# A change to a kernel

A Trainium2 kernel in raw Bass. Each change is traced through the code before it is run; then its result is given, and at the end why.

## The inputs

The reference program's inputs, by name, type and shape:

~~~text
x: float32 [4, 512, 128]
ctx_1024: float32 [4, 77, 128]
L0_ffn_gate_w: float32 [128, 8]
L0_ffn_bias: float32 [8]
L0_ffn_up_w: float32 [8, 128, 512]
L0_ffn_up_b: float32 [8, 512]
L0_ffn_down_w: float32 [8, 512, 128]
L0_ffn_down_b: float32 [8, 128]
L0_ffn_sw_up: float32 [128, 512]
L0_ffn_sb_up: float32 [512]
L0_ffn_sw_down: float32 [512, 128]
L0_ffn_sb_down: float32 [128]
~~~

## The kernel

This version passes the check below. Parts that the changes do not touch are left out, as marked.

~~~python
from contextlib import ExitStack
import concourse.bass as bass
from concourse import mybir
F32 = mybir.dt.float32
F16 = mybir.dt.float16
BF16 = mybir.dt.bfloat16
U32 = mybir.dt.uint32
ALU = mybir.AluOpType
ACT = mybir.ActivationFunctionType
AX_X = mybir.AxisListType.X
P = 128
B, S, H = 4, 512, 128
SMALL = 77
TILES = B * S // P
TPB = S // P
BLOCKS = 16
W = S // BLOCKS
STEPS = SMALL + BLOCKS - 1
LANES = B * BLOCKS
DIST_BOUNDS = 0, 4, 16, 40, STEPS
PAIRS = 2 * (W + 1)
SHIP_BOUNDS = 0, 40, 62, 86, STEPS
PER = 3
QS = -(-(SMALL + 1) // PER)
ABOVE = PER * QS - SMALL
GROUP = 32
READ_BOUNDS = 0, *((s - BLOCKS + ABOVE + 1) // PER for s in SHIP_BOUNDS[2:-1]), QS
LOW = 4 * S
LAG = 14
TERMS = 3
POOL_TILES = 0, 2, 2, 1
PAD = BLOCKS - 1
PITCH = B * S
DRAM_ROWS = SMALL + 2 * PAD + (B - 1) * BLOCKS
CHOICE_PITCH = 2 * PITCH
D_PIECES = 11
BIG = 1e30
EPS = 1e-5
E, TOP = 8, 2
I = 4 * H
NCH = I // P
SLOTS = 2
Y_SLOTS = 4
HALVES = 2
ET = 2 * P
PARTS = ET // P
TILES_EACH = B * S // ET
EXPERT_TILES = (TOP * B * S + E * (ET - 1)) // ET
WSCALE = 256.0
OUT_SCALE = 0.1
def build(nc, x, ctx_in, gate_w, gate_b, up_w, up_b, down_w, down_b, sw_up, sb_up, sw_down, sb_down, out):
    with ExitStack() as stack:
        def sb(name, shape, dt=F32):
            return stack.enter_context(nc.sbuf_tensor(name, shape, dt))
        def sem(name):
            return stack.enter_context(nc.semaphore(name))
        banks = [stack.enter_context(nc.psum_tensor(f"bank{i}", [P, 512], F32)) for i in range(8)]
# ... lines 58 to 77 left out
        ident = sb("ident", [P, P])
# ... lines 79 to 97 left out
        x2 = sb("x2", [P, TILES, H])
        def piece(n):
            return arena_d[:, n * I:(n + 1) * I] if n < D_PIECES else arena_g[:, (n - D_PIECES) * I:(n - D_PIECES + 1) * I]
        exits = arena_b[:, 0:PER * S].bitcast(F16).rearrange("p (k s) -> p k s", k=PER)
        def halves(arena, first, n=1):
            return arena[:, first * S // 2:(first + n) * S // 2].bitcast(F16)
        targets = [halves(arena_b, 2 * PER + k) for k in range(PER)]
# ... lines 105 to 137 left out
        met = sb("met", [P, TILES, E])
# ... lines 139 to 161 left out
        yT_lo = arena_a[:, TILES * P // 2:TILES * P].bitcast(F16)
        by_token = arena_b[:, 0:TILES * H], arena_c[:, 0:TILES * H]
        accT = arena_d[:, 0:B * S]
        gatesT = ysqT[0:E + 1, :, :].rearrange("e b s -> e (b s)")
        def within(arena, start, shape, dt=F32):
            n = 1
            for m in shape:
                n *= m
            n = n // 2 if dt == F16 else n
            view = arena[:, start:start + n]
            view = view.bitcast(F16) if dt == F16 else view
            names = " ".join("abc"[:len(shape)])
            sizes = dict(zip("abc", shape))
            return view.rearrange(f"p ({names}) -> p {names}", **sizes), start + n
        x_flat = x_sb[:].rearrange("p n d -> p (n d)")
        total, at = within(x_flat, 0, (2, TPB, H))
        result, at = within(x_flat, at, (2, TPB, H))
        hid, at = within(arena_f, 0, (SLOTS, HALVES, I * PARTS // HALVES))
        hid_hi, at = within(arena_d, TILES * H, (SLOTS, HALVES, I * PARTS // HALVES), F16)
        shared_hi = [within(arena_b, b * NCH * S // 2, (NCH, S), F16)[0] for b in range(B - 1)]
        shared_hi.append(within(arena_f, 2 * B * S, (NCH, S), F16)[0])
        y_row, at = within(arena_d, at, (Y_SLOTS, PARTS, H))
        xT_hi, at = within(arena_d, at, (SLOTS, ET), F16)
        S_LAST = at
        xT_lo, at = within(arena_a, TILES * P, (SLOTS, ET), F16)
        hid_lo, at = within(arena_g, 0, (SLOTS, HALVES, I * PARTS // HALVES), F16)
        shared_g, at = within(arena_g, at, (2, S))
        shared_lo = []
        for b in range(B - 1):
            half, at = within(arena_g, at, (NCH, S), F16)
            shared_lo.append(half)
        shared_lo.append(within(arena_d, S_LAST, (NCH, S), F16)[0])
        x_row, at = within(arena_g, at, (SLOTS, PARTS, H + 2))
        row_and_place2, at = within(arena_c, 0, (TILES, H + 2))
        weight = row_and_place[:, :, H + 1], row_and_place2[:, :, H + 1]
        padding = sb("padding", [P, H + 2])
        result_weight = sb("result_weight", [P, EXPERT_TILES * PARTS])
        result_place = sb("result_place", [P, EXPERT_TILES * PARTS], U32)
        peak = sb("peak", [P, B, TPB])
        peak_eps = sb("peak_eps", [P, B, TPB])
        inv_peak = sb("inv_peak", [P, B, TPB])
        dist_dram = nc.dram_tensor("dist_dram", (DRAM_ROWS, PITCH), F32, kind="Internal")
        choice_dram = nc.dram_tensor("choice_dram", (DRAM_ROWS, CHOICE_PITCH), F16, kind="Internal")
        sorted_dram = nc.dram_tensor("sorted_dram", (EXPERT_TILES * ET, H + 2), F32, kind="Internal")
        expert_dram = nc.dram_tensor("expert_dram", (TOP * B * S, H), F32, kind="Internal")
# ... lines 207 to 296 left out
        xT_hi_ready = sem("xT_hi_ready")
        xT_ready = sem("xT_ready")
        up_done = sem("up_done")
        gelu_done = sem("gelu_done")
        hid_hi_ready = sem("hid_hi_ready")
        hid_ready = sem("hid_ready")
        y_done = sem("y_done")
        y_row_ready = sem("y_row_ready")
        y_row_out = [sem(f"y_row_out{k}") for k in range(Y_SLOTS)]
        s_up_done = sem("s_up_done")
        s_gelu_done = sem("s_gelu_done")
        s_hi_ready = sem("s_hi_ready")
        s_hid_ready = sem("s_hid_ready")
        s_down_done = sem("s_down_done")
        accT_ready = sem("accT_ready")
        acc_in_psum = sem("acc_in_psum")
        by_token_in = [sem(f"by_token_in{b}") for b in range(B)]
        pair_ready = sem("pair_ready")
        tail = sem("tail")
        total_ready = sem("total_ready")
        peak_ready = sem("peak_ready")
        result_ready = sem("result_ready")
        scaled_by_act = sem("scaled_by_act")
        result_by_pool = sem("result_by_pool")
        out_done = [sem(f"out_done{i}") for i in range(2)]
        x_tiles = x.rearrange("b (n p) d -> b p n d", p=P)
        out_tiles = out.rearrange("b (n p) d -> b p n d", p=P)
        UP_BANK = 0
        XT_BANKS = 4, 7
        S_DOWN_BANKS = 7, 5
        S_UP_BANKS = 6, 3
        Y_BANKS = 5, 6
        SPLIT_BANKS = 5, 6
        WALK_BANK = 4
        TERM_BANKS = 7, 4
        BOUNDS_BANK = 7
        def batch_tiles(b):
            return slice(b * TPB, (b + 1) * TPB)
        def group_list(g):
            return list(range(g * TPB, (g + 1) * TPB))
        def skewed(dram, s0, s1):
            return bass.AP(tensor=dram, offset=(PAD + s0 - (BLOCKS - 1)) * PITCH + B * S - W,
                           ap=[[PITCH - W, LANES], [PITCH, s1 - s0], [1, W]])
        def matrix_rows(dram, r0, r1, b0=0, b1=B, c0=0, c1=S):
            return bass.AP(tensor=dram, offset=(PAD + r0 + BLOCKS * b0) * PITCH + (B - 1 - b0) * S + c0,
                           ap=[[PITCH, r1 - r0], [BLOCKS * PITCH - S, b1 - b0], [1, c1 - c0]])
        def tiles_of_yT(v, g):
            return v.rearrange("p (t c) -> p t c", c=P)[:, batch_tiles(g), :]
        def skewed_choice(s0, s1):
            return bass.AP(tensor=choice_dram, offset=(PAD + s0 - (BLOCKS - 1)) * CHOICE_PITCH + CHOICE_PITCH - 2 * W,
                           ap=[[CHOICE_PITCH - 2 * W, LANES], [CHOICE_PITCH, s1 - s0], [1, 2 * W]])
        def choice_rows(b, q0, q1):
            return bass.AP(tensor=choice_dram,
                           offset=(PAD + PER * q0 - ABOVE + BLOCKS * b) * CHOICE_PITCH + (B - 1 - b) * 2 * S,
                           ap=[[PER * CHOICE_PITCH, q1 - q0], [CHOICE_PITCH, PER], [1, 2 * S]])
        above_first = bass.AP(tensor=choice_dram, offset=(PAD - ABOVE) * CHOICE_PITCH + (B - 1) * 2 * S,
                              ap=[[BLOCKS * CHOICE_PITCH - 2 * S, B], [CHOICE_PITCH, ABOVE], [1, 2 * S]])
        def read_rows(engine, k, batches):
            q0, q1 = READ_BOUNDS[k - 1], READ_BOUNDS[k]
            for b in batches:
                engine.dma_start(row_plane[b * GROUP + q0:b * GROUP + q1, :].rearrange("q (t c) -> q t c", t=PER),
                                 choice_rows(b, q0, q1)).then_inc(rows_in, 16)
        def summed(n):
            return banks[n // TPB][:, n % TPB * H:(n % TPB + 1) * H]
        def walk(engine, b, meet):
            at, kept, word = [slice(0, 1)], 0, slice(0, 1)
            for n in range(1, QS):
                q = QS - n
                bits = engine.value_load(exits[b * GROUP + q:b * GROUP + q + 1, 0, word].bitcast(mybir.dt.uint16))
                column = bits & (2 * S - 2)
                word = bass.ds(column, 1)
                at.append(bass.ds(column, 1))
                if n >= LAG:
                    if n == LAG:
                        engine.wait_ge(part_exits_ready, PER - 1)
                    last = meet(QS - 1 - kept, at[kept])
                    kept += 1
            while kept < QS:
                last = meet(QS - 1 - kept, at[kept])
                kept += 1
            return last
        block = stack.enter_context(nc.Block())
        @block.sync
        def _(sp):
            for b in range(B):
                sp.dma_start(x_sb[:, batch_tiles(b), :], x_tiles[b]).then_inc(x_in[b], 16)
            sp.wait_ge(big_ready, 1)
            for r0 in (-PAD, SMALL):
# ... lines 385 to 413 left out
            def ship(k):
                s0, s1 = SHIP_BOUNDS[k], SHIP_BOUNDS[k + 1]
                sp.wait_ge(compared, s1)
                sp.dma_start(skewed_choice(s0, s1), choice[:, s0:s1].rearrange("l s a w -> l s (a w)")
                             ).then_inc(choice_out[k], 16)
# ... lines 419 to 425 left out
            for k in (2, 3):
                sp.wait_ge(choice_out[k], 16)
                read_rows(sp, k, range(B // 2))
            def load(j, k):
                rows = sorted_dram.ap()[j * ET:(j + 1) * ET, :].rearrange("(p n) d -> p n d", n=PARTS)
                sp.dma_start(x_row[:, k], rows).then_inc(x_row_in[k], 16)
            sp.wait_ge(scattered, 16 * TOP * TILES)
            for k in range(SLOTS):
                load(k, k)
            for j in range(SLOTS, EXPERT_TILES):
                sp.wait_ge(xT_in_psum, j - SLOTS + 1)
                sp.wait_ge(place_kept, j - SLOTS + 1)
                load(j, j % SLOTS)
            for k in range(Y_SLOTS):
                sp.wait_ge(y_row_out[k], 16 * PARTS * len(range(k, EXPERT_TILES, Y_SLOTS)))
            for b in range(B):
                for k in range(TOP):
                    first = k * B * S + b * S
                    sp.dma_start(by_token[k][:, b * S:(b + 1) * S].rearrange("p (n d) -> p n d", d=H),
                                 expert_dram.ap()[first:first + S, :].rearrange("(n p) d -> p n d", p=P)
                                 ).then_inc(by_token_in[b], 16)
            for b in range(B):
                sp.wait_ge(result_ready, b + 1)
                if sum(POOL_TILES[:b + 1]):
                    sp.wait_ge(result_by_pool, sum(POOL_TILES[:b + 1]))
                sp.dma_start(out_tiles[b], result[:, b % 2, :, :]).then_inc(out_done[b % 2], 16)
            for i in range(2):
                sp.wait_ge(out_done[i], 16 * B // 2)
        @block.gpsimd
        def _(pool):
            pool.memset(ident[:], 0.0).then_inc(pool_step, 1)
            pool.memset(ones[:], 1.0)
            pool.memset(eps[:], EPS)
            pool.wait_ge(pool_step, 1)
            pool.affine_select(out=ident[:], in_=ident[:], compare_op=ALU.not_equal, fill=1.0, base=0,
                               pattern=[[-1, P]], channel_multiplier=1).then_inc(const_ready, 1)
            pool.memset(big[:], BIG).then_inc(big_ready, 1)
            pool.memset(best[:, :, 0], BIG)
            pool.memset(cost[:, 0, :], BIG)
            pool.memset(ends[:], 0.0).then_inc(pool_step, 1)
            pool.wait_ge(pool_step, 2)
            pool.affine_select(out=ends[:], in_=ends[:], compare_op=ALU.not_equal, fill=1.0, base=1 - BLOCKS,
                               pattern=[[-BLOCKS, B]], channel_multiplier=1).then_inc(pads_ready, 1)
# ... lines 469 to 484 left out
            pool.tensor_tensor(own_q[:, 0:2], own_q[:, 0:2], own_q[:, 2:4], ALU.add)
            pool.tensor_tensor(own_row[:, 0:2], own_row[:, 0:2], own_row[:, 2:4], ALU.add).then_inc(pool_step, 1)
            pool.wait_ge(pool_step, 5)
            pool.tensor_tensor(own_q[:, 0], own_q[:, 0], own_q[:, 1], ALU.add)
            pool.tensor_tensor(own_row[:, 0], own_row[:, 0], own_row[:, 1], ALU.add).then_inc(walk_const_ready, 1)
            pool.memset(same_token[:], 1.0)
            pool.memset(gates[:, :, E], WSCALE)
# ... lines 492 to 501 left out
            pool.iota(tile_no[:], pattern=[[1, EXPERT_TILES]], base=0, channel_multiplier=0,
                      allow_small_or_imprecise_dtypes=True).then_inc(pool_step, 1)
            pool.wait_ge(pool_step, 6)
            pool.memset(carry_on[:, :, 0], 0.0)
# ... lines 506 to 518 left out
            def meet(q, column):
                group = slice(GROUP, 2 * GROUP)
                return pool.tensor_copy(met_at[group, q, :].unsqueeze(2), exits[group, :, column])
# ... lines 522 to 525 left out
            pool.iota(row_and_place2[:, :, H], pattern=[[P, TILES]], base=B * S, channel_multiplier=1,
                      allow_small_or_imprecise_dtypes=True).then_inc(second_rows, 1)
            for g in range(TPB):
                pool.wait_ge(y2_ready, g + 1)
# ... lines 530 to 541 left out
            def keep_place(j):
                pool.wait_ge(x_row_in[j % SLOTS], 16 * (j // SLOTS + 1))
                pool.tensor_copy(result_weight[:, j * PARTS:(j + 1) * PARTS], x_row[:, j % SLOTS, :, H + 1])
                pool.tensor_copy(result_place[:, j * PARTS:(j + 1) * PARTS], x_row[:, j % SLOTS, :, H]
                                 ).then_inc(place_kept, 1)
            ahead = 2 * SLOTS
            for j in range(ahead):
                keep_place(j)
            for j in range(EXPERT_TILES):
                if j + ahead < EXPERT_TILES:
                    keep_place(j + ahead)
                pool.wait_ge(place_kept, j + 1)
                pool.wait_ge(y_row_ready, j + 1)
                for n in range(PARTS):
                    place_of = result_place[:, j * PARTS + n:j * PARTS + n + 1]
                    pool.indirect_dma_start(
                        out=expert_dram.ap(), in_=y_row[:, j % Y_SLOTS, n, :], in_offset=None,
                        out_offset=bass.IndirectOffsetOnAxis(ap=place_of, axis=0),
                        bounds_check=TOP * B * S - 1, oob_is_err=False
                    ).then_inc(y_row_out[j % Y_SLOTS], 16)
            for b in range(B):
                cols = slice(b * S, (b + 1) * S)
                pool.wait_ge(by_token_in[b], 16 * TOP)
                pool.tensor_tensor(by_token[0][:, cols], by_token[0][:, cols], by_token[1][:, cols], ALU.add
                                   ).then_inc(pair_ready, 1)
            done = 0
            for b in range(B):
                for n in range(TPB - POOL_TILES[b], TPB):
                    done += 1
                    pool.wait_ge(scaled_by_act, done)
                    pool.tensor_tensor(result[:, b % 2, n, :], result[:, b % 2, n, :], x2[:, b * TPB + n, :], ALU.add
                                       ).then_inc(result_by_pool, 1)
        @block.scalar
        def _(act):
            act.dma_start(ctx_sb[:], ctx_in.rearrange("b i d -> i b d")).then_inc(ctx_ld, 16)
            act.wait_ge(ctx_ld, 16)
            for b in range(B):
                act.activation(ctxsq[:], ctx_sb[:, b, :], ACT.Square, accum_out=aa[:, b:b + 1]).then_inc(aa_ready, 1)
                act.wait_ge(aa_ready, b + 1)
            act.wait_ge(ctxT_in_psum, 1)
            act.mul(ctxm2T[:].rearrange("p b i -> p (b i)"), banks[7][:, 0:B * SMALL], -2.0).then_inc(ctxT_ready, 1)
            act.wait_ge(const_ready, 1)
            for b in range(B + 1):
                if b < B:
                    t = batch_tiles(b)
                    act.wait_ge(var_ready, b + 1)
                    act.activation(sd[:, t], mv[:, t, 1], ACT.Sqrt, bias=eps[:]).then_inc(sd_ready, 1)
                if b:
                    act.wait_ge(yT_in_psum, b)
                    act.activation(yT[:, b - 1, :], banks[b - 1][:], ACT.Copy).then_inc(yT_ready, 1)
                    act.activation(ysqT[:, b - 1, :], banks[b - 1][:], ACT.Square).then_inc(yT_ready, 1)
            for b in range(B):
# ... lines 594 to 600 left out
            act.wait_ge(scaled_ready, 1)
            act.activation(gate_hi[:], gate_ld[:], ACT.Copy).then_inc(small_hi, 1)
            for n in range(2 * (E + 1) + 1):
                if n < 2 * (E + 1):
# ... lines 605 to 608 left out
                if n:
                    lo = up_lo if n % 2 == 1 else down_lo
                    act.wait_ge(rest_in_psum, n)
                    act.activation(lo[:, (n - 1) // 2 * I:((n - 1) // 2 + 1) * I], banks[SPLIT_BANKS[(n - 1) % 2]][:],
                                   ACT.Copy).then_inc(halves_lo, 1)
            act.activation(minus_small[:], minus_one[0:SMALL, 0:SMALL], ACT.Copy)
            act.activation(ctx_terms[:, 0], ctx_sb[:], ACT.Copy).then_inc(terms_ready, 1)
            for k in range(1, TERMS):
                act.wait_ge(term_in_psum, k)
                act.activation(ctx_terms[:, k].rearrange("p b d -> p (b d)"), banks[TERM_BANKS[k - 1]][0:SMALL, :], ACT.Copy
                               ).then_inc(terms_ready, 1)
            for k in (2, 3):
                act.wait_ge(choice_out[k], 16)
                read_rows(act, k, range(B // 2, B))
            def keep(to, row, a, scale, done):
                act.activation(to.rearrange("p (k c) -> p k c", c=W), row_choice[:, row, :, a, :], ACT.Copy, scale=scale
                               ).then_inc(done, 1)
            act.wait_ge(rows_in, 16 * B * (len(READ_BOUNDS) - 1))
            keep(stays[0], 0, 0, 1.0, stays_ready)
            for row in range(1, PER):
                keep(lowered[row], row, 1, -LOW / 2, lowered_ready)
                keep(stays[row], row, 0, 1.0, stays_ready)
            def meet(q, column):
                group = slice(0, GROUP)
                return act.activation(met_at[group, q, :].unsqueeze(2), exits[group, :, column], ACT.Copy)
            act.wait_ge(whole_exits_ready, 1)
            walk(act, 0, meet).then_inc(walked_by_act, 1)
            def keep_sum(b):
                act.activation(x2[:, batch_tiles(b), :], banks[b][:].rearrange("p (n d) -> p n d", d=H), ACT.Copy
                               ).then_inc(x2_ready, 1)
            for g in range(TPB + 2):
# ... lines 640 to 643 left out
                if 0 < g <= TPB:
                    act.wait_ge(shift_ready, g)
                    for t in group_list(g - 1):
                        last = act.activation(y[:, t, :], summed(t), ACT.Identity, bias=shift[:, t:t + 1],
                                              scale=rstd[:, t:t + 1])
                    last.then_inc(y2_ready, 1)
                if g == 1:
                    keep_sum(0)
                if g > 1:
                    act.wait_ge(y2T_in_psum, g - 1)
                    act.activation(tiles_of_yT(yT_hi, g - 2), banks[4 + g - 2][:].rearrange("p (b t) -> p b t", t=P),
                                   ACT.Copy).then_inc(y2T_hi_ready, 1)
            act.wait_ge(logits_ready, 1)
            act.activation(score[:], logits[:], ACT.Sigmoid).then_inc(score_ready, 1)
# ... lines 658 to 660 left out
            for b in range(B):
                act.activation(gatesT[:, b * S:(b + 1) * S], banks[b][0:E + 1, :], ACT.Copy).then_inc(gatesT_ready, 1)
            def shared():
                def keep_down(b):
                    act.wait_ge(s_down_done, b + 1)
                    act.activation(accT[:, b * S:(b + 1) * S], banks[S_DOWN_BANKS[b % 2]][:], ACT.Copy
                                   ).then_inc(accT_ready, 1)
                for n in range(B * NCH):
# ... lines 669 to 671 left out
                    act.activation(shared_g[:, n % 2, :], banks[S_UP_BANKS[n % 2]][:], ACT.Gelu,
                                   bias=up_bias[:, E, n % NCH:n % NCH + 1], scale=1.0 / WSCALE).then_inc(s_gelu_done, 1)
                    if n % NCH == NCH - 1 and n >= 3 * NCH - 1:
                        keep_down(n // NCH - 2)
                for b in range(B - 2, B):
                    keep_down(b)
            def x_high(j, k):
                act.wait_ge(xT_in_psum, j + 1)
                act.activation(xT_hi[:, k, :], banks[XT_BANKS[k]][:, 0:ET], ACT.Copy).then_inc(xT_hi_ready, 1)
            def gelu(j, k):
                for m in range(HALVES):
                    act.wait_ge(up_done, j * HALVES + (m + 1))
                    for q in range(NCH // HALVES):
                        cols = slice(q * ET, (q + 1) * ET)
                        bias = tile_bias[:, j:j + 1, m * (NCH // HALVES) + q]
                        last = act.activation(hid[:, k, m, cols], banks[UP_BANK + HALVES * k + m][:, cols], ACT.Gelu,
                                              bias=bias, scale=1.0 / WSCALE)
                    last.then_inc(gelu_done, 1)
            def y_copy(j):
                act.wait_ge(y_done, j + 1)
                if j >= Y_SLOTS:
                    act.wait_ge(y_row_out[j % Y_SLOTS], j // Y_SLOTS * (16 * PARTS))
                for n in range(PARTS):
                    last = act.activation(y_row[:, j % Y_SLOTS, n], banks[Y_BANKS[j % SLOTS]][:, n * H:(n + 1) * H],
                                          ACT.Copy, scale=result_weight[:, j * PARTS + n:j * PARTS + n + 1])
                last.then_inc(y_row_ready, 1)
            shared()
            for j in range(SLOTS):
                x_high(j, j)
            act.wait_ge(tile_bias_ready, NCH)
            for j in range(EXPERT_TILES + SLOTS):
                if j == EXPERT_TILES - 1:
                    act.wait_ge(place_kept, EXPERT_TILES)
                if j >= SLOTS:
                    y_copy(j - SLOTS)
                if j < EXPERT_TILES:
                    gelu(j, j % SLOTS)
                if j + SLOTS < EXPERT_TILES:
                    x_high(j + SLOTS, j % SLOTS)
            for b in range(B):
                if POOL_TILES[b]:
                    act.wait_ge(tail, 2 * b + 2)
                    if b >= 2:
                        act.wait_ge(out_done[b % 2], 16 * (b // 2))
                for n in range(TPB - POOL_TILES[b], TPB):
                    act.activation(result[:, b % 2, n, :], total[:, b % 2, n, :], ACT.Copy,
                                   scale=inv_peak[:, b, n:n + 1]).then_inc(scaled_by_act, 1)
        @block.tensor
        def _(pe):
            pe.wait_ge(const_ready, 1)
            pe.wait_ge(ctx_ld, 16)
            for b in range(B):
                mm = pe.transpose(banks[7][:, b * SMALL:(b + 1) * SMALL], ctx_sb[:, b, :], ident[0:SMALL, 0:SMALL])
            mm.then_inc(ctxT_in_psum, 1)
            for b in range(B + 1):
                if b < B:
                    for n in range(TPB):
                        pe.wait_ge(y_ready, b * TPB + n + 1)
                        mm = pe.transpose(banks[b][:, n * P:(n + 1) * P], y[:, b * TPB + n, :], ident[:])
                    mm.then_inc(yT_in_psum, 1)
                if b:
                    if b == 1:
# ... lines 734 to 754 left out
            for k in range(1, TERMS):
                o = banks[TERM_BANKS[k - 1]][0:SMALL, :]
                pe.matmul(o, ident[0:SMALL, 0:SMALL], ctx_sb[:].rearrange("p b d -> p (b d)"), start=True, stop=False)
                for n in range(k):
                    pe.wait_ge(terms_ready, n + 1)
                    mm = pe.matmul(o, minus_small[:], ctx_terms[:, n].rearrange("p b d -> p (b d)"), start=False,
                                   stop=n == k - 1)
                mm.then_inc(term_in_psum, 1)
            pe.wait_ge(up_bias_ready, 1)
            for b in range(B):
                pe.matmul(banks[b][:], ident[:], x_sb[:, batch_tiles(b), :].rearrange("p n d -> p (n d)"),
                          start=True, stop=False)
            def meet(q, column):
                return pe.matmul(banks[WALK_BANK][:, q * PER:(q + 1) * PER], minus_one[:], exits[:, :, column],
                                 start=True, stop=True)
# ... lines 770 to 774 left out
            for end in range(2):
                o = banks[BOUNDS_BANK][0:SMALL, end * B:(end + 1) * B]
                for k in range(PER):
                    first = 2 + end + ABOVE - k
                    mm = pe.matmul(o, own_row[:, 0, first:first + SMALL], met_batch[:, k, :], start=k == 0,
                                   stop=k == PER - 1)
            mm.then_inc(bounds_in_psum, 1)
            for g in range(B):
                pe.wait_ge(on_path_ready, g + 1)
                for n in range(TPB):
                    for k in reversed(range(TERMS)):
                        mm = pe.matmul(summed(g * TPB + n), on_path[:, g, n * P:(n + 1) * P], ctx_terms[:, k, g, :],
                                       start=False, stop=n == TPB - 1 and k == 0)
                mm.then_inc(added_in_psum, 1)
            for g in range(TPB):
                pe.wait_ge(y2_ready, g + 1)
# ... lines 791 to 815 left out
            def three_passes(o, a_hi, a_lo, b_hi, b_lo, start, stop):
                pe.matmul(o, a_hi, b_hi, start=start, stop=False)
                pe.matmul(o, a_hi, b_lo, start=False, stop=False)
                return pe.matmul(o, a_lo, b_hi, start=False, stop=stop)
            def shared_up(b, c):
                n = b * NCH + c
                if n == 1:
                    pe.wait_ge(gatesT_ready, B)
                if n >= 2:
                    pe.wait_ge(s_gelu_done, n - 1)
                w = slice(E * I + c * P, E * I + (c + 1) * P)
                t = slice(b * S, (b + 1) * S)
                three_passes(banks[S_UP_BANKS[n % 2]][:], up_hi[:, w], up_lo[:, w], yT_hi[:, t], yT_lo[:, t],
                             True, True).then_inc(s_up_done, 1)
            def shared_down(b):
                pe.wait_ge(s_hid_ready, (b + 1) * NCH)
                if b >= 2:
                    pe.wait_ge(accT_ready, b - 1)
                o = banks[S_DOWN_BANKS[b % 2]][:]
                pe.matmul(o, down_b_all[:], gatesT[:, b * S:(b + 1) * S], start=True, stop=False)
                for c in range(NCH):
                    w = slice(E * I + c * P, E * I + (c + 1) * P)
                    mm = three_passes(o, down_hi[:, w], down_lo[:, w], shared_hi[b][:, c, :], shared_lo[b][:, c, :],
                                      False, c == NCH - 1)
                mm.then_inc(s_down_done, 1)
            def shared():
                for b in range(B + 2):
                    if b < B:
                        for c in range(NCH):
                            shared_up(b, c)
                    if b >= 2:
                        shared_down(b - 2)
            expert_reg = [pe.alloc_register(f"expert{k}") for k in range(SLOTS)]
            def turn(j, k):
                pe.wait_ge(x_row_in[k], (j // SLOTS + 1) * 16)
                for n in range(PARTS):
                    mm = pe.transpose(banks[XT_BANKS[k]][:, n * P:(n + 1) * P], x_row[:, k, n, 0:H], ident[:])
                mm.then_inc(xT_in_psum, 1)
            def up(j, k):
                pe.reg_load(expert_reg[k], tile_expert[0:1, j:j + 1])
                e = pe.snap(expert_reg[k], min_val=0, max_val=E - 1)
                pe.wait_ge(xT_ready, j + 1)
                for m in range(HALVES):
                    for q in range(NCH // HALVES):
                        c = m * (NCH // HALVES) + q
                        o = banks[UP_BANK + HALVES * k + m][:, q * ET:(q + 1) * ET]
                        w = bass.ds(e * I + c * P, P)
                        mm = three_passes(o, up_hi[:, w], up_lo[:, w], xT_hi[:, k, :], xT_lo[:, k, :], True, True)
                    mm.then_inc(up_done, 1)
            def down(j, k):
                e = pe.snap(expert_reg[k], min_val=0, max_val=E - 1)
                pe.wait_ge(hid_ready, j * HALVES + HALVES)
                for n in range(PARTS):
                    for c in range(NCH):
                        w = bass.ds(e * I + c * P, P)
                        m, q = c // (NCH // HALVES), c % (NCH // HALVES)
                        h = slice(q * ET + n * P, q * ET + (n + 1) * P)
                        mm = three_passes(banks[Y_BANKS[k]][:, n * H:(n + 1) * H], hid_hi[:, k, m, h], hid_lo[:, k, m, h],
                                          down_hi[:, w], down_lo[:, w], c == 0, c == NCH - 1)
                mm.then_inc(y_done, 1)
            shared()
            pe.wait_ge(table_ready, 1)
            pe.wait_ge(accT_ready, B)
            for j in range(SLOTS):
                turn(j, j)
            for j in range(EXPERT_TILES + SLOTS):
                if j >= SLOTS:
                    down(j - SLOTS, j % SLOTS)
                if j < EXPERT_TILES:
                    up(j, j % SLOTS)
                if j + SLOTS < EXPERT_TILES:
                    turn(j + SLOTS, j % SLOTS)
            pe.wait_ge(gelu_done, EXPERT_TILES * HALVES)
            for t in range(TILES):
                mm = pe.transpose(banks[t // TPB][:, t % TPB * P:(t % TPB + 1) * P], accT[:, t * P:(t + 1) * P], ident[:])
                if t % TPB == TPB - 1:
                    mm.then_inc(acc_in_psum, 1)
        @block.vector
        def _(dve):
            def norm_stats(src, tiles, done, stats_sem, var_sem):
                for n in tiles:
                    ins = dve.bn_stats(stats[:, n, :], src(n))
                ins.then_inc(stats_sem, 1)
                dve.wait_ge(stats_sem, done + 1)
                for n in tiles:
                    ins = dve.bn_aggr(mv[:, n, :], stats[:, n, :])
                ins.then_inc(var_sem, 1)
            def norm_apply(src, b, sd_sem, rstd_sem, y_sem):
                t = batch_tiles(b)
                dve.wait_ge(sd_sem, b + 1)
                dve.reciprocal(rstd[:, t], sd[:, t]).then_inc(rstd_sem, 1)
                dve.wait_ge(rstd_sem, b + 1)
                for n in range(b * TPB, (b + 1) * TPB):
                    ins = dve.tensor_scalar(y[:, n, :], src[:, n, :], mv[:, n, 0:1], rstd[:, n:n + 1],
                                            ALU.subtract, ALU.mult)
                    if y_sem is y_ready:
                        ins.then_inc(y_sem, 1)
                if y_sem is not y_ready:
                    ins.then_inc(y_sem, 1)
            for b in range(B + 1):
                if b < B:
# ... lines 917 to 925 left out
            dve.wait_ge(pads_ready, 1)
            dve.tensor_reduce(end_lane[:], ends[:], AX_X, ALU.max).then_inc(lanes_ready, 1)
            dve.wait_ge(lanes_ready, 1)
            dve.tensor_scalar(dsk[:, :, 0], best[:, :, 0], end_lane[:, 0:1], None, ALU.mult).then_inc(lanes_ready, 1)
            dve.tensor_scalar(cost[:, 0, 0:1], end_lane[:, 0:1], -BIG, BIG, ALU.mult, ALU.add
                              ).then_inc(lanes_ready, 1)
            dve.wait_ge(lanes_ready, 3)
            to_right = [min(lane + 1, 31) for lane in range(32)]
            for s in range(STEPS):
# ... lines 935 to 945 left out
                dve.tensor_tensor_scan(cost[:, s + 1, :], best[:, s, :], dsk[:, s, :], edge[:, s % 2:s % 2 + 1],
                                       ALU.min, ALU.add).then_inc(cost_ready, 1)
                dve.tensor_tensor(goes_diag[:, s], cost[:, s, 0:W], cost[:, s, 1:W + 1], ALU.is_le)
            dve.wait_ge(cost_ready, STEPS)
            dve.tensor_tensor(goes_left[:, STEPS - 1], cost[:, STEPS, 0:W], best[:, STEPS - 1, 1:W + 1], ALU.is_lt
                              ).then_inc(compared, 1)
            def lift(row, src, to, done):
                dve.wait_ge(lowered_ready, row)
                dve.tensor_tensor(below, src, lowered[row], ALU.add).then_inc(table_step, 1)
                dve.wait_ge(table_step, done + 1)
                dve.tensor_tensor(below[:, 1:S], below[:, 1:S], src[:, 0:S - 1], ALU.max).then_inc(table_step, 1)
                dve.wait_ge(table_step, done + 2)
                dve.wait_ge(stays_ready, row + 1)
                return dve.tensor_tensor_scan(to, stays[row], below, 0.0, ALU.mult, ALU.min)
            def aim(row):
                return dve.tensor_tensor(targets[row].rearrange("p (k c) -> p k c", c=W),
                                         columns[:].rearrange("p (k c) -> p k c", c=W), row_choice[:, row, :, 1, :],
                                         ALU.subtract)
            def leave(row, to):
                return dve.tensor_tensor_scan(to, stays[row], targets[row], 0.0, ALU.mult, ALU.min)
# ... lines 966 to 1007 left out
            def own(group):
                return own_q[group, 0, :].unsqueeze(1).to_broadcast([group.stop - group.start, PER, QS])
# ... lines 1010 to 1025 left out
            def trace_path(b):
                dve.tensor_scalar(held[:, b], columns[0:SMALL], bounds[:, 0, b:b + 1], bounds[:, 1, b:b + 1],
                                  ALU.max, ALU.min).then_inc(held_ready, 1)
                dve.wait_ge(held_ready, b + 1)
                dve.tensor_tensor(on_path[:, b], held[:, b], columns[0:SMALL], ALU.is_equal).then_inc(on_path_ready, 1)
# ... lines 1031 to 1049 left out
            def per_tile(v):
                return v.unsqueeze(2).to_broadcast([P, TILES, E])
            def per_expert(v):
                return v.unsqueeze(1).to_broadcast([P, TILES, E])
            def each_tile(v, n=TILES):
                return v.unsqueeze(2).to_broadcast([P, E, n])
            steps = [0]
            def routed(ins, meanwhile=None):
                steps[0] += 1
                ins.then_inc(route, 1)
                if meanwhile:
                    meanwhile()
                dve.wait_ge(route, steps[0])
# ... lines 1063 to 1066 left out
            for k, sc in enumerate((score, score2)):
# ... lines 1068 to 1072 left out
                if k == 0:
                    routed(dve.scalar_tensor_tensor(score2[:], pick[:, 0], -4.0, score[:], ALU.mult, ALU.add))
            dve.tensor_tensor(picked[:], pick[:, 0], pick[:, 1], ALU.add).then_inc(picked_ready, 1)
            routed(dve.scalar_tensor_tensor(denom[:], top[:, 0, :], 1e-6, top[:, 1, :], ALU.add, ALU.add))
            routed(dve.reciprocal(denom[:], denom[:]))
# ... lines 1078 to 1085 left out
            routed(dve.tensor_reduce(tiles_of[:], exceeds[:], AX_X, ALU.add),
                   lambda: dve.tensor_tensor(offset[:], banks[4][:, 0:P].rearrange("p (e n) -> p e n", e=E), running[:],
                                             ALU.add).then_inc(aside_ready, 1))
            routed(dve.tensor_tensor_scan(tiles_upto[:], ones[:, 0:E], tiles_of[:], 0.0, ALU.mult, ALU.add))
            routed(dve.tensor_tensor(tiles_before[:], tiles_upto[:], tiles_of[:], ALU.subtract))
# ... lines 1091 to 1093 left out
            routed(dve.tensor_tensor(part[:, 0], pick[:, 0], place[:], ALU.mult),
                   lambda: dve.tensor_tensor(part[:, 1], pick[:, 1], place[:], ALU.mult).then_inc(aside_ready, 1))
            with nc.allow_low_precision(reason="one whole number and zeros"):
                for k in range(TOP):
# ... lines 1098 to 1102 left out
            for k in range(TOP):
                routed(dve.scalar_tensor_tensor(part[:, k], pick[:, k], WSCALE, per_tile(weight[k]),
                                                ALU.mult, ALU.mult))
            dve.tensor_tensor(gates[:, :, 0:E], part[:, 0], part[:, 1], ALU.add).then_inc(gates_ready, 1)
            def every_tile(v):
                return v.unsqueeze(1).to_broadcast([P, EXPERT_TILES, E])
# ... lines 1109 to 1112 left out
            def shared():
# ... lines 1114 to 1123 left out
                for c in range(NCH):
                    routed(dve.tensor_tensor(past[:], started[:], every_tile(up_bias[:, 0:E, c]), ALU.mult))
                    ins = dve.tensor_reduce(tile_bias[:, :, c], past[:], AX_X, ALU.add)
                    ins.then_inc(tile_bias_ready, 1)
                    dve.wait_ge(tile_bias_ready, c + 1)
            def x_low(j, k):
                dve.wait_ge(xT_hi_ready, j + 1)
                dve.tensor_tensor(xT_lo[:, k, :], banks[XT_BANKS[k]][:, 0:ET], xT_hi[:, k, :], ALU.subtract
                                  ).then_inc(xT_ready, 1)
            def hid_halves(j, k):
                for m in range(HALVES):
                    dve.wait_ge(gelu_done, j * HALVES + (m + 1))
                    dve.tensor_copy(hid_hi[:, k, m, :], hid[:, k, m, :]).then_inc(hid_hi_ready, 1)
                    dve.wait_ge(hid_hi_ready, j * HALVES + (m + 1))
                    dve.tensor_tensor(hid_lo[:, k, m, :], hid[:, k, m, :], hid_hi[:, k, m, :], ALU.subtract
                                      ).then_inc(hid_ready, 1)
            shared()
            for j in range(SLOTS):
                x_low(j, j)
            for j in range(EXPERT_TILES):
                hid_halves(j, j % SLOTS)
                if j + SLOTS < EXPERT_TILES:
                    x_low(j + SLOTS, j % SLOTS)
            def add_shared(b):
                dve.wait_ge(pair_ready, b + 1)
                if b >= 2:
                    dve.wait_ge(result_ready, b - 1)
                    if sum(POOL_TILES[:b - 1]):
                        dve.wait_ge(result_by_pool, sum(POOL_TILES[:b - 1]))
                dve.wait_ge(acc_in_psum, b + 1)
                dve.tensor_tensor(total[:, b % 2].rearrange("p n d -> p (n d)"), by_token[0][:, b * S:(b + 1) * S],
                                  banks[b][:], ALU.add).then_inc(total_ready, 1)
            def find_peak(b):
                dve.wait_ge(total_ready, b + 1)
                dve.tensor_reduce(peak[:, b, :], total[:, b % 2], AX_X, ALU.max, apply_absolute_value=True
                                  ).then_inc(peak_ready, 1)
            add_shared(0)
            find_peak(0)
            for b in range(B):
                dve.wait_ge(peak_ready, b + 1)
                dve.tensor_scalar(peak_eps[:, b, :], peak[:, b, :], 1e-6 * WSCALE / OUT_SCALE, None, ALU.add
                                  ).then_inc(tail, 1)
                if b + 1 < B:
                    add_shared(b + 1)
                dve.wait_ge(tail, 2 * b + 1)
                dve.reciprocal(inv_peak[:, b, :], peak_eps[:, b, :]).then_inc(tail, 1)
                if b + 1 < B:
                    find_peak(b + 1)
                dve.wait_ge(tail, 2 * b + 2)
                if b >= 2:
                    dve.wait_ge(out_done[b % 2], 16 * (b // 2))
                for n in range(TPB - POOL_TILES[b]):
                    ins = dve.scalar_tensor_tensor(result[:, b % 2, n, :], total[:, b % 2, n, :],
                                                   inv_peak[:, b, n:n + 1], x2[:, b * TPB + n, :], ALU.mult, ALU.add)
                ins.then_inc(result_ready, 1)
_INS = ["x", "ctx_1024"] + ["L0_ffn_" + n for n in ("gate_w", "bias", "up_w", "up_b", "down_w", "down_b",
                                                   "sw_up", "sb_up", "sw_down", "sb_down")]
def kernel(**inputs):
    import numpy as np
    import concourse.bacc as bacc
    from concourse.bass_utils import run_bass_kernel_spmd
    nc = bacc.Bacc("TRN2", target_bir_lowering=False, num_devices=1)
    arrays, args = {}, []
    for name in _INS:
        a = np.ascontiguousarray(inputs[name])
        arrays[f"in_{name}"] = a
        args.append(nc.dram_tensor(f"in_{name}", a.shape, mybir.dt.from_np(a.dtype), kind="ExternalInput").ap())
    args.append(nc.dram_tensor("out_0", (B, S, H), F32, kind="ExternalOutput").ap())
    build(nc, *args)
    r = run_bass_kernel_spmd(nc, [arrays], core_ids=[0])
    return r.results[0]["out_0"]
~~~

## The check

Each version is built for the chip and then run in the instruction-level simulator with its race detector on. The run must end, and the outputs must be finite and agree with the reference within bounds. A version can fail by a data race, a semaphore race, a deadlock, NaN or inf, wrong values, a read of memory that it has not written, or a refusal by the build. The simulator fills memory that was never written with NaN and refuses most reads of bytes that still belong to an earlier tile. The race detector takes semaphore waits and drains, with what follows from them, as order. Queue order serves between TensorE's matmuls and transposes, except in the row-tile case below; on another engine it does not order a compute instruction's write after an earlier compute instruction's read, whatever the distance. It also counts as data races, when nothing orders them, two engines on one PSUM bank and 32-partition quadrant, reads included; two matmuls from different row tiles of one tiling mode into one bank and quadrant; and two Pool instructions in which different Q7 cores both read or both write the same 16 partitions, the cores being counted from each operand's start partition. A wait on an engine's compute instruction covers its earlier compute instructions. Most reads of SBUF or PSUM bytes last written under another tensor's name are refused, padding included.

## Change 1, to the kernel above

~~~diff
--- before.py
+++ after.py
@@ -28,7 +28,6 @@
 LOW = 4 * S
 LAG = 14
 TERMS = 3
-POOL_TILES = 0, 2, 2, 1
 PAD = BLOCKS - 1
 PITCH = B * S
 DRAM_ROWS = SMALL + 2 * PAD + (B - 1) * BLOCKS
@@ -174,8 +173,7 @@
             sizes = dict(zip("abc", shape))
             return view.rearrange(f"p ({names}) -> p {names}", **sizes), start + n
         x_flat = x_sb[:].rearrange("p n d -> p (n d)")
-        total, at = within(x_flat, 0, (2, TPB, H))
-        result, at = within(x_flat, at, (2, TPB, H))
+        result, at = within(x_flat, 0, (B, TPB, H))
         hid, at = within(arena_f, 0, (SLOTS, HALVES, I * PARTS // HALVES))
         hid_hi, at = within(arena_d, TILES * H, (SLOTS, HALVES, I * PARTS // HALVES), F16)
         shared_hi = [within(arena_b, b * NCH * S // 2, (NCH, S), F16)[0] for b in range(B - 1)]
@@ -309,16 +307,13 @@
         s_hid_ready = sem("s_hid_ready")
         s_down_done = sem("s_down_done")
         accT_ready = sem("accT_ready")
-        acc_in_psum = sem("acc_in_psum")
-        by_token_in = [sem(f"by_token_in{b}") for b in range(B)]
-        pair_ready = sem("pair_ready")
+        total_in_psum = sem("total_in_psum")
+        by_token_in = [sem(f"by_token_in{k}") for k in range(TOP)]
         tail = sem("tail")
-        total_ready = sem("total_ready")
         peak_ready = sem("peak_ready")
         result_ready = sem("result_ready")
         scaled_by_act = sem("scaled_by_act")
-        result_by_pool = sem("result_by_pool")
-        out_done = [sem(f"out_done{i}") for i in range(2)]
+        out_done = sem("out_done")
         x_tiles = x.rearrange("b (n p) d -> b p n d", p=P)
         out_tiles = out.rearrange("b (n p) d -> b p n d", p=P)
         UP_BANK = 0
@@ -356,6 +351,12 @@
             for b in batches:
                 engine.dma_start(row_plane[b * GROUP + q0:b * GROUP + q1, :].rearrange("q (t c) -> q t c", t=PER),
                                  choice_rows(b, q0, q1)).then_inc(rows_in, 16)
+        def read_results(engine, k):
+            for b in range(B):
+                first = k * B * S + b * S
+                engine.dma_start(by_token[k][:, b * S:(b + 1) * S].rearrange("p (n d) -> p n d", d=H),
+                                 expert_dram.ap()[first:first + S, :].rearrange("(n p) d -> p n d", p=P)
+                                 ).then_inc(by_token_in[k], 16)
         def summed(n):
             return banks[n // TPB][:, n % TPB * H:(n % TPB + 1) * H]
         def walk(engine, b, meet):
@@ -438,19 +439,11 @@
                 load(j, j % SLOTS)
             for k in range(Y_SLOTS):
                 sp.wait_ge(y_row_out[k], 16 * PARTS * len(range(k, EXPERT_TILES, Y_SLOTS)))
-            for b in range(B):
-                for k in range(TOP):
-                    first = k * B * S + b * S
-                    sp.dma_start(by_token[k][:, b * S:(b + 1) * S].rearrange("p (n d) -> p n d", d=H),
-                                 expert_dram.ap()[first:first + S, :].rearrange("(n p) d -> p n d", p=P)
-                                 ).then_inc(by_token_in[b], 16)
+            read_results(sp, 0)
             for b in range(B):
                 sp.wait_ge(result_ready, b + 1)
-                if sum(POOL_TILES[:b + 1]):
-                    sp.wait_ge(result_by_pool, sum(POOL_TILES[:b + 1]))
-                sp.dma_start(out_tiles[b], result[:, b % 2, :, :]).then_inc(out_done[b % 2], 16)
-            for i in range(2):
-                sp.wait_ge(out_done[i], 16 * B // 2)
+                sp.dma_start(out_tiles[b], result[:, b, :, :]).then_inc(out_done, 16)
+            sp.wait_ge(out_done, 16 * B)
         @block.gpsimd
         def _(pool):
             pool.memset(ident[:], 0.0).then_inc(pool_step, 1)
@@ -559,18 +552,6 @@
                         out_offset=bass.IndirectOffsetOnAxis(ap=place_of, axis=0),
                         bounds_check=TOP * B * S - 1, oob_is_err=False
                     ).then_inc(y_row_out[j % Y_SLOTS], 16)
-            for b in range(B):
-                cols = slice(b * S, (b + 1) * S)
-                pool.wait_ge(by_token_in[b], 16 * TOP)
-                pool.tensor_tensor(by_token[0][:, cols], by_token[0][:, cols], by_token[1][:, cols], ALU.add
-                                   ).then_inc(pair_ready, 1)
-            done = 0
-            for b in range(B):
-                for n in range(TPB - POOL_TILES[b], TPB):
-                    done += 1
-                    pool.wait_ge(scaled_by_act, done)
-                    pool.tensor_tensor(result[:, b % 2, n, :], result[:, b % 2, n, :], x2[:, b * TPB + n, :], ALU.add
-                                       ).then_inc(result_by_pool, 1)
         @block.scalar
         def _(act):
             act.dma_start(ctx_sb[:], ctx_in.rearrange("b i d -> i b d")).then_inc(ctx_ld, 16)
@@ -708,14 +689,14 @@
                     gelu(j, j % SLOTS)
                 if j + SLOTS < EXPERT_TILES:
                     x_high(j + SLOTS, j % SLOTS)
-            for b in range(B):
-                if POOL_TILES[b]:
-                    act.wait_ge(tail, 2 * b + 2)
-                    if b >= 2:
-                        act.wait_ge(out_done[b % 2], 16 * (b // 2))
-                for n in range(TPB - POOL_TILES[b], TPB):
-                    act.activation(result[:, b % 2, n, :], total[:, b % 2, n, :], ACT.Copy,
-                                   scale=inv_peak[:, b, n:n + 1]).then_inc(scaled_by_act, 1)
+            for k in range(Y_SLOTS):
+                act.wait_ge(y_row_out[k], 16 * PARTS * len(range(k, EXPERT_TILES, Y_SLOTS)))
+            read_results(act, 1)
+            for b in range(B):
+                act.wait_ge(tail, 2 * b + 2)
+                for n in range(TPB):
+                    last = act.activation(result[:, b, n, :], summed(b * TPB + n), ACT.Copy, scale=inv_peak[:, b, n:n + 1])
+                last.then_inc(scaled_by_act, 1)
         @block.tensor
         def _(pe):
             pe.wait_ge(const_ready, 1)
@@ -886,10 +867,16 @@
                 if j + SLOTS < EXPERT_TILES:
                     turn(j + SLOTS, j % SLOTS)
             pe.wait_ge(gelu_done, EXPERT_TILES * HALVES)
-            for t in range(TILES):
-                mm = pe.transpose(banks[t // TPB][:, t % TPB * P:(t % TPB + 1) * P], accT[:, t * P:(t + 1) * P], ident[:])
-                if t % TPB == TPB - 1:
-                    mm.then_inc(acc_in_psum, 1)
+            for b in range(B):
+                pe.matmul(banks[b][:], padding[:, 0:H], accT[:, b * S:(b + 1) * S], start=True, stop=False)
+                for t in group_list(b):
+                    pe.matmul(summed(t), accT[:, t * P:(t + 1) * P], ident[:], start=False, stop=False)
+            for b in range(B):
+                for k in range(TOP):
+                    pe.wait_ge(by_token_in[k], 16 * (b + 1))
+                    mm = pe.matmul(banks[b][:], ident[:], by_token[k][:, b * S:(b + 1) * S], start=False,
+                                   stop=k == TOP - 1)
+                mm.then_inc(total_in_psum, 1)
         @block.vector
         def _(dve):
             def norm_stats(src, tiles, done, stats_sem, var_sem):
@@ -1144,38 +1131,23 @@
                 hid_halves(j, j % SLOTS)
                 if j + SLOTS < EXPERT_TILES:
                     x_low(j + SLOTS, j % SLOTS)
-            def add_shared(b):
-                dve.wait_ge(pair_ready, b + 1)
-                if b >= 2:
-                    dve.wait_ge(result_ready, b - 1)
-                    if sum(POOL_TILES[:b - 1]):
-                        dve.wait_ge(result_by_pool, sum(POOL_TILES[:b - 1]))
-                dve.wait_ge(acc_in_psum, b + 1)
-                dve.tensor_tensor(total[:, b % 2].rearrange("p n d -> p (n d)"), by_token[0][:, b * S:(b + 1) * S],
-                                  banks[b][:], ALU.add).then_inc(total_ready, 1)
             def find_peak(b):
-                dve.wait_ge(total_ready, b + 1)
-                dve.tensor_reduce(peak[:, b, :], total[:, b % 2], AX_X, ALU.max, apply_absolute_value=True
-                                  ).then_inc(peak_ready, 1)
-            add_shared(0)
-            find_peak(0)
-            for b in range(B):
+                dve.wait_ge(total_in_psum, b + 1)
+                dve.tensor_reduce(peak[:, b, :], banks[b][:].rearrange("p (n d) -> p n d", d=H), AX_X, ALU.max,
+                                  apply_absolute_value=True).then_inc(peak_ready, 1)
                 dve.wait_ge(peak_ready, b + 1)
                 dve.tensor_scalar(peak_eps[:, b, :], peak[:, b, :], 1e-6 * WSCALE / OUT_SCALE, None, ALU.add
                                   ).then_inc(tail, 1)
-                if b + 1 < B:
-                    add_shared(b + 1)
                 dve.wait_ge(tail, 2 * b + 1)
                 dve.reciprocal(inv_peak[:, b, :], peak_eps[:, b, :]).then_inc(tail, 1)
-                if b + 1 < B:
-                    find_peak(b + 1)
-                dve.wait_ge(tail, 2 * b + 2)
-                if b >= 2:
-                    dve.wait_ge(out_done[b % 2], 16 * (b // 2))
-                for n in range(TPB - POOL_TILES[b]):
-                    ins = dve.scalar_tensor_tensor(result[:, b % 2, n, :], total[:, b % 2, n, :],
-                                                   inv_peak[:, b, n:n + 1], x2[:, b * TPB + n, :], ALU.mult, ALU.add)
-                ins.then_inc(result_ready, 1)
+            def add_x2(b):
+                dve.wait_ge(scaled_by_act, b + 1)
+                dve.tensor_tensor(result[:, b], result[:, b], x2[:, batch_tiles(b), :], ALU.add).then_inc(result_ready, 1)
+            for b in range(B):
+                find_peak(b)
+                if b:
+                    add_x2(b - 1)
+            add_x2(B - 1)
 _INS = ["x", "ctx_1024"] + ["L0_ffn_" + n for n in ("gate_w", "bias", "up_w", "up_b", "down_w", "down_b",
                                                    "sw_up", "sb_up", "sw_down", "sb_down")]
 def kernel(**inputs):
~~~

### Trace

1. The hunks, in order.
 - `POOL_TILES` goes.
 - `total` goes. `result` becomes `(B, TPB, H)` at column 0 of `x_flat`.
 - Semaphores: `acc_in_psum`, `pair_ready`, `total_ready` and `result_by_pool` go, and `total_in_psum` comes. `by_token_in` is now one per k (2, was one per batch, 4), and `out_done` is a single one.
 - `read_results(engine, k)` is new: four loads of expert_dram into `by_token[k]`, all on `by_token_in[k]`.
 - SP issues `read_results(sp, 0)`, then four stores on `out_done`.
 - Pool loses its pair adds and result adds.
 - Act waits `y_row_out`, issues `read_results(act, 1)`, then scales PSUM into `result`.
 - PE accumulates into banks 0 to 3: a `padding` matmul, four transposing matmuls, then two identity matmuls per batch.
 - DVE takes the peak from PSUM and adds `x2` in place.

2. Space of `result`. 4*4*128 = 2048 columns; `x_flat` holds 16*128 = 2048. The old `total` plus `result` also took 1024 + 1024. The bytes still belong to `x_sb`, so the name matches, and every `result[:, b, n]` is written by Act before DVE reads it. PE's read of `x_sb` into banks 0 to 3 comes long before, and Act reaches the tail only after PE's later matmuls through `y_done`. This closes.

3. PE's new accumulation. `pe.matmul(banks[b][:], padding[:, 0:H], accT[...], start=True, stop=False)` has stationary [128,128], moving [128,512], output one whole bank: legal sizes, all fp32. The start clears the bits over the whole bank and four quadrants and then sets all 512 columns. The next four, `pe.matmul(summed(t), accT[:, t*P:(t+1)*P], ident[:], start=False...)`, add accT transposed, as `lhsT.T @ rhs` gives. For b=0 they cover columns 0:128 to 384:512, for b=3 the same in bank 3. Only one start is made per bank, so no partial sum is lost.

4. Is `padding` zero in columns 0:H? Its write is in left-out lines, so the value cannot be confirmed. It is shaped as one row of `sorted_dram`, whose first H columns are token data, so zeros there are likely. Nothing printed shows otherwise.

5. Are banks 0 to 3 free when PE starts? `pe.wait_ge(gelu_done, EXPERT_TILES * HALVES)` covers every gelu read of banks 0 to 3. DVE's `x_low` reads banks 4 and 7, and `y_copy` reads 5 and 6. Earlier Act reads (`keep_sum`, `gatesT`) precede gelu on Act itself. After that, bank b is read by DVE behind `total_in_psum` b+1, and by Act behind `tail` 2b+2, which comes after DVE's peak of that bank. PE does not return to bank b. While Act is on bank 0, DVE is on bank 1 and PE on bank 2: separate banks. No collision.

6. Are the by_token destinations free? `by_token[0]` is `arena_b`, which held `shared_hi`; `by_token[1]` is `arena_c`, with `row_and_place2`. SP and Act both wait for all `y_row_out`, whose scatters follow `y_row_ready`, `y_done` and so PE's shared matmuls. The scatter of `row_and_place2` is covered by `scattered`, before any `x_row` load. Those orders close, and expert_dram is fully written before it is loaded.

7. The load semaphores. `read_results(sp, 0)` issues, with no wait between them, four DMAs for b = 0, 1, 2, 3, each `.then_inc(by_token_in[k], 16)`. The same holds for Act with k = 1. PE then does `pe.wait_ge(by_token_in[k], 16 * (b + 1))`.
 - b=0, k=0: the wait is for 16. All four loads can be in flight, so up to 64 increments are coming to this semaphore.
 - b=1: the wait is for 32, b=2 for 48; both are meetable by mixtures.
 - b=3: the wait is for 64, which only the full set can reach.
Can 16 be reached without load 0? The Trainium skill's page on DMA says that completion is not FIFO per issuing engine, that each of up to 16 engines adds its own +1 on finishing, and that two in-flight DMAs sharing one semaphore let the wait for the first pass early. So eight engines done with loads 0 and 1 give 16 while half of load 0 is missing.

8. Does something else order the four loads? Between the `dma_start`s stands only the Python loop over b. The preceding waits are on `y_row_out`, which are common to all four. SP's next wait, `result_ready`, is after all four. Queue order on SP is not taken by the check as order among these four loads' increments. Nothing closes it: the matmul on `by_token[0][:, 0:512]` is not ordered after its load, and the wait of 16 can be met by different increments.

9. Is it the same as other counted waits in the kernel? `x_row_in[k]` is cumulative, but `load(j)` is issued only after `xT_in_psum` and `place_kept` reach j-1, each of which followed a wait for the earlier load. `y_row_out[k]` is likewise held by `y_row_ready`, which follows `y_copy`'s wait. `rows_in` and `scattered` are waited for in full. The old `by_token_in[b]` carried two loads and was waited for at 16*TOP, its full count. So only the new waits stop at a partial count with loads open.

10. The single `out_done`: four stores, one wait for 16*B = 64, the full count. No partial wait remains, and no slot is reused because `result` has four batches. This one closes.

11. The DVE and Act tail. `find_peak(0)`: peak_ready 1, tail 1, then the wait for 1, reciprocal, tail 2. Act waits 2, scales four tiles, scaled_by_act 1. DVE then `find_peak(1)` and `add_x2(0)`, whose wait for 1 covers Act's four writes. The last is `add_x2(3)` at scaled_by_act 4, then result_ready 4. `tail` and `peak_ready` are raised by DVE alone in order. SP's store waits result_ready b+1. No cycle appears: Act depends on DVE's peak of b, while DVE's add of b-1 depends on Act's scale of b-1. All operands (one PSUM tensor input for DVE, PSUM source and SBUF scale for Act) are legal.

12. Weighing. The layout, banks, accumulation and tail close. The unclosed place is `wait_ge(by_token_in[k], 16 * (b + 1))` for b = 0 to 2 with four unordered loads on one semaphore. It is structural on every schedule for a detector of ambiguous waits; the data race on `by_token` is its consequence and would be met only after the wait itself. The forecast is a semaphore race at PE's first wait on `by_token_in`. The doubt left is whether the simulator treats loads of one queue as completing in turn.

Verdict before the run: it fails with a semaphore race (chance of passing: 16 in 100).

### Result

The version failed with a semaphore race.

~~~text
SemaphoreRace: PE (I-5338) waits for semaphore $227 by_token_in0 >= 16, which can be met by SP (I-192) (incremented it to 16) and also by SP (I-195) (incremented it to 64): on hardware the wait may pass after either.
~~~

## Trying a fix

Steps 7 and 8 found this fault. PE's wait for `by_token_in0 >= 16` can be met by SP (I-192) or SP (I-195): four open loads share `by_token_in[0]`, and Act's share `by_token_in[1]`. One semaphore per batch, waited at its full `16 * TOP`, leaves no partial count.

~~~diff
--- before.py
+++ after.py
@@ -309,5 +309,5 @@
         accT_ready = sem("accT_ready")
         total_in_psum = sem("total_in_psum")
-        by_token_in = [sem(f"by_token_in{k}") for k in range(TOP)]
+        by_token_in = [sem(f"by_token_in{b}") for b in range(B)]
         tail = sem("tail")
         peak_ready = sem("peak_ready")
@@ -357,5 +357,5 @@
                 engine.dma_start(by_token[k][:, b * S:(b + 1) * S].rearrange("p (n d) -> p n d", d=H),
                                  expert_dram.ap()[first:first + S, :].rearrange("(n p) d -> p n d", p=P)
-                                 ).then_inc(by_token_in[k], 16)
+                                 ).then_inc(by_token_in[b], 16)
         def summed(n):
             return banks[n // TPB][:, n % TPB * H:(n % TPB + 1) * H]
@@ -873,6 +873,6 @@
                     pe.matmul(summed(t), accT[:, t * P:(t + 1) * P], ident[:], start=False, stop=False)
             for b in range(B):
+                pe.wait_ge(by_token_in[b], 16 * TOP)
                 for k in range(TOP):
-                    pe.wait_ge(by_token_in[k], 16 * (b + 1))
                     mm = pe.matmul(banks[b][:], ident[:], by_token[k][:, b * S:(b + 1) * S], start=False,
                                    stop=k == TOP - 1)
~~~

Each `by_token_in[b]` receives 16 from SP and 16 from Act, so 32 needs both loads, whichever engine finishes first, and no later increment exists. Two semaphores are added to the failing version, still below the passing kernel's count. `rows_in` already mixes both issuers. Neither engine's loads depend on PE's tail, so no cycle arises. The remaining risk is what the first fault hid, chiefly whether `padding` holds zeros in columns 0:H, which rests on left-out lines. Chance of passing: 86 in 100.

The patched version passed the check.

The pass confirms that a full count of 32 per batch removes the ambiguous wait, in the simulator; the patched version was not run on a chip. The patch cures the fault and keeps the change's layout and accumulation. It gives up one overlap: the `by_token[0]` matmul of a batch now also waits for Act's load of `by_token[1]`. The `padding` risk in the forecast was a guess at left-out lines; the outputs stayed within bounds.

## Why change 1 failed

The deciding rule is in the Trainium skill's DMA page: each engine posts its own +1, loads need not complete in issue order, and a wait can pass early when two in-flight DMAs share its semaphore. Before the change each batch had its own semaphore, waited for at 16 * `TOP`. A chip would be harmed too: the identity matmul could read `by_token[0]` before its columns land; the page reports stale reads on trn2 from this pattern.

The trace in hindsight. Steps 7 and 8 decided it. Step 9 holds: `j - SLOTS + 1` with `SLOTS` = 2 is j-1 as a count, and `y_copy`'s wait holds `y_row_out[k]` for j >= `Y_SLOTS`; the first four tiles have no such wait and need none, each being first on its semaphore. Step 4 rested on left-out lines and a guess about `padding`; the patched version's pass, with the same `padding` matmul, settles that doubt for the simulator. The doubt at the end of step 12, about loads of one queue, is settled by the message: the checker lets a later load meet the wait.

To carry over. When a change moves several DMA loads onto one semaphore, check whether each wait asks for the full count of the loads in flight on it; a partial count does not say which load has landed, unless every load it leaves out is ordered after the wait or after the increments that the wait counts.
